# A change to a kernel

A Trainium2 kernel in raw Bass. Each change is traced through the code before it is run; then its result is given, and at the end why.

## The inputs

From the reference program:

~~~python
kernel_name = 'mk_seq_preln_d1_jaxref_r4_02b838'
_drawn_inputs = setup_inputs
def setup_inputs(seed: int=0):
    np.random.seed(seed)
    _w = jnp.asarray
    def _L0_attn_setup():
        import jax, jax.numpy as jnp
        import numpy as np
        NUM_HEADS = 16
        key = jax.random.key(seed)
        ks = jax.random.split(key, 4)
        B, S, D = (2, 512, 256)
        x = jax.random.normal(ks[0], (B, S, D), dtype=jnp.float32)
        W_exp = jax.random.normal(ks[1], (D, 3 * D), dtype=jnp.float32) * (1.0 / np.sqrt(D))
        b_exp = jnp.zeros((3 * D,), dtype=jnp.float32)
        W_comp = jax.random.normal(ks[2], (D, D), dtype=jnp.float32) * (1.0 / np.sqrt(D))
        b_comp = jnp.zeros((D,), dtype=jnp.float32)
        return {'x': x, 'W_exp': W_exp, 'b_exp': b_exp, 'W_comp': W_comp, 'b_comp': b_comp}
    _L0_attn_in = _L0_attn_setup()
    def _L0_ffn_setup():
        import jax, jax.numpy as jnp
        import numpy as np
        DIM = 256
        HIDDEN = 768
        SCALE = 1.0 / 127.0
        def _dequant(w_int, dtype):
            return w_int.astype(dtype) * jnp.asarray(SCALE, dtype)
        key = jax.random.key(seed)
        k_x, k_g, k_u, k_d = jax.random.split(key, 4)
        x = jax.random.normal(k_x, (4, 512, DIM), dtype=jnp.float32)
        w_gate = jax.random.randint(k_g, (HIDDEN, DIM), -127, 128, dtype=jnp.int32)
        w_up = jax.random.randint(k_u, (HIDDEN, DIM), -127, 128, dtype=jnp.int32)
        w_down = jax.random.randint(k_d, (DIM, HIDDEN), -127, 128, dtype=jnp.int32)
        return {'x': x, 'w_gate': w_gate, 'w_up': w_up, 'w_down': w_down}
    _L0_ffn_in = _L0_ffn_setup()
    _d = {'L0_attn_x': _L0_attn_in['x'], 'L0_attn_W_exp': _L0_attn_in['W_exp'], 'L0_attn_b_exp': _L0_attn_in['b_exp'], 'L0_attn_W_comp': _L0_attn_in['W_comp'], 'L0_attn_b_comp': _L0_attn_in['b_comp'], 'L0_ffn_w_gate': _L0_ffn_in['w_gate'], 'L0_ffn_w_up': _L0_ffn_in['w_up'], 'L0_ffn_w_down': _L0_ffn_in['w_down']}
    _x0 = _d['L0_attn_x']
    _d['L0_attn_x'] = jax.random.normal(jax.random.fold_in(jax.random.key(seed), 1), (2, 2048, 256), dtype=_x0.dtype)
    del _x0
    return _d
def setup_inputs(seed=0):
    import zlib
    import numpy as np
    out = dict(_drawn_inputs(seed))
    spreads = {'L0_attn_b_exp': (0.0, 0.1), 'L0_attn_b_comp': (0.0, 0.1)}
    factors = {}
    for name, (base, spread) in spreads.items():
        noise = np.random.default_rng([zlib.crc32(name.encode()), seed]).standard_normal(out[name].shape)
        drawn = base * np.exp(spread * noise) if base else spread * noise
        out[name] = jnp.asarray(drawn.astype(out[name].dtype))
    for name, factor in factors.items():
        out[name] = (out[name] * factor).astype(out[name].dtype)
    return out
~~~

## The kernel

This version passes the check below. Parts that the changes do not touch are left out, as marked.

~~~python
import concourse.bass as bass
from concourse import mybir
from contextlib import ExitStack
# ... lines 4 to 10 stand in the diff
P = 128
B, S, D = 2, 2048, 256
H = 16
HD = D // H
TOK = B * S
FH = 768
EPS = 1e-5
SCALE = HD ** -0.5
W_SCALE = 1.0 / 127.0
CH = 512
NCH = TOK // CH
CT = CH // P
KD = D // P
QKT = 2 * D // P
VB = D * CT // CH
MF = FH // P
QC = S // CH
KT = S // P
UH = 4
UG = H // UH
PAIRS = UH // 2
HALF = 3 * HD
ROWS = PAIRS * HALF
# ... lines 34 to 42 stand in the diff
    return ctx.enter_context(nc.sbuf_tensor(name, shape, dt))
def wait_apart(eng, sem, count, passed):
    eng.wait_ge(sem, count)
    if not isinstance(count, int):
# ... lines 47 to 53 stand in the diff
        w = sbuf(nc, ctx, "w", [P, KD, 3 * D])
        w_hi = sbuf(nc, ctx, "w_hi", [P, KD, 3 * D], F32R)
        w_lo = sbuf(nc, ctx, "w_lo", [P, KD, 3 * D], F32R)
        bqk = sbuf(nc, ctx, "bqk", [P, QKT])
# ... lines 58 to 66 left out
        qk_hi = sbuf(nc, ctx, "qk_hi", [P, QKT, CH], F32R)
        qk_lo = sbuf(nc, ctx, "qk_lo", [P, QKT, CH], F32R)
        vs = sbuf(nc, ctx, "vs", [P, CT, D])
        t_ps = banks(nc, ctx, "xT_ps", KD)
        qk_ps = banks(nc, ctx, "qk_ps", QKT)
        v_ps = banks(nc, ctx, "v_ps", VB)
        w_in, b_in, x_in = sem("w_in"), sem("b_in"), sem("x_in")
        ident_set, ident_made, exponent_set = sem("ident_set"), sem("ident_made"), sem("exponent_set")
        w_hi_done, w_lo_done = sem("w_hi_done"), sem("w_lo_done")
        stats_done, aggr_done, rstd_done, normed = sem("stats_done"), sem("aggr_done"), sem("rstd_done"), sem("normed")
        eps_added, passed = sem("eps_added"), sem("passed")
        turned, xT_hi_done, xT_lo_done = sem("turned"), sem("xT_hi_done"), sem("xT_lo_done")
# ... lines 79 to 84 stand in the diff
            def load_x(n):
                sp.dma_start(xt[:], x[bass.ds(n * CH, CH), :].rearrange("(t p) d -> p t d", p=P)).then_inc(x_in, 16)
            def store(n):
                for m in range(QKT):
                    sp.wait_ge(qk_lo_done, n * QKT + (m + 1 + QKT))
                    for part, half in enumerate((qk_hi, qk_lo)):
                        sp.dma_start(qk_scratch[part, m * P:(m + 1) * P, bass.ds(n * CH, CH)],
                                     half[:, m, :].bitcast(F32)).then_inc(qk_stored[m], 16)
                sp.wait_ge(v_done, n * 2 + (2 + VB))
                sp.dma_start(v_scratch[bass.ds(n * CH, CH), :].rearrange("(t p) d -> p t d", p=P),
                             vs[:]).then_inc(v_stored, 16)
            for m in range(QKT):
                sp.sem_inc(qk_stored[m], FREE)
            sp.sem_inc(v_stored, FREE)
            load_x(0)
            sp.dma_start(w[:], w_exp.rearrange("(k p) n -> p k n", p=P)).then_inc(w_in, 16)
            sp.dma_start(bqk[:], b_exp[0:2 * D].rearrange("(m p) -> p m", p=P),
                         allow_slow_non_contiguous=True).then_inc(b_in, 16)
            sp.dma_start(bv[:], b_exp[2 * D:3 * D].rearrange("(a d) -> a d", a=1).to_broadcast([P, D])).then_inc(b_in, 16)
# ... lines 104 to 116 stand in the diff
        @block.gpsimd
        def _(pool):
            pool.memset(ident[:], 0.0).then_inc(ident_set, 1)
            pool.wait_ge(ident_set, 1)
            pool.affine_select(out=ident[:], in_=ident[:], compare_op=ALU.not_equal, fill=1.0, base=0,
                               pattern=[[-1, P]], channel_multiplier=1).then_inc(ident_made, 1)
            def inverse_deviation(n):
                wait_apart(pool, aggr_done, n * CT + CT, passed)
                pool.tensor_scalar(var_eps[:], meanvar[:, :, 1], EPS, None, ALU.add).then_inc(eps_added, 1)
                pool.wait_ge(eps_added, n + 1)
# ... lines 127 to 134 stand in the diff
                for k in range(KD):
                    act.wait_ge(turned, n * KD + k + 1)
                    act.activation(xT_hi[:, b, k, :], t_ps[k][:], ACT.Copy).then_inc(xT_hi_done, 1)
            def qk_high(n):
                for m in range(QKT):
                    act.wait_ge(qk_full, n * QKT + m + 1)
                    act.wait_ge(qk_stored[m], n * 32 + FREE)
# ... lines 142 to 198 left out
        def _(pe):
# ... lines 200 to 208 left out
            def project_chunk(n, b):
                pe.wait_ge(xT_lo_done, n * KD + KD)
                for m in range(QKT):
                    pe.wait_ge(qk_lo_done, n * QKT + (m + 1))
                    for i, (k, (wx, xx)) in enumerate([(k, t) for k in range(KD) for t in terms]):
                        mm = pe.matmul(qk_ps[m][:], wx[:, k, m * P:(m + 1) * P], xx[:, b, k, :],
                                       start=(i == 0), stop=(i == 3 * KD - 1))
                    mm.then_inc(qk_full, 1)
                for t in range(CT):
                    if t % 2 == 0:
                        pe.wait_ge(v_done, n * 2 + (t // 2 + 1))
                    for i, (k, (wx, xx)) in enumerate([(k, t_) for k in range(KD) for t_ in terms]):
                        mm = pe.matmul(v_ps[t // 2][:, (t % 2) * D:(t % 2 + 1) * D], xx[:, b, k, t * P:(t + 1) * P],
                                       wx[:, k, 2 * D:3 * D], start=(i == 0), stop=(i == 3 * KD - 1))
                    if t % 2:
                        mm.then_inc(v_full, 1)
# ... lines 225 to 227 left out
            with pe.Fori(0, NCH // 2 - 1) as i:
                for b in range(2):
                    turn(i * 2 + b + 1)
                    project_chunk(i * 2 + b, b)
# ... lines 232 to 263 stand in the diff
        max_rows = sbuf(nc, ctx, "max_rows", [2 * UH, 2, CH], F32R)
        ctxT = sbuf(nc, ctx, "ctxT", [P, 2, CH])
        inv_sum = sbuf(nc, ctx, "inv_sum", [P, 2, CT * UH])
        ctx_out = sbuf(nc, ctx, "ctx_out", [P, 2, CT * UH, HD])
        ring = banks(nc, ctx, "ring", RING)
        score_ps = [ctx.enter_context(nc.psum_tensor(f"score_ps{p}", [P, 2, CH], F32)) for p in range(PAIRS)]
        out_ps = banks(nc, ctx, "out_ps", 1)[0]
        room = probs[:].rearrange("p n e q -> p (n e q)")
        WN = MF * D
        w_int = [room[:, 0:WN].bitcast(I32), room[:, WN:2 * WN].bitcast(I32)]
# ... lines 274 to 299 stand in the diff
        def ring_start(s):
# ... lines 301 to 308 stand in the diff
                step(i, 1, False, False)
                step(i + 1, 0, False, False)
            step(UG - 1, 1, False, True)
# ... lines 312 to 336 stand in the diff
                toks = slice(b * S + c * CH, b * S + (c + 1) * CH)
                to = ctx_scratch[toks, bass.ds(i * (UH * HD), UH * HD)].rearrange("(t p) f -> p t f", p=P)
# ... lines 339 to 406 stand in the diff
                    pool.wait_ge(w_rest, w)
                pool.tensor_copy(w_f32, w_int[w % 2]).then_inc(w_cast, 1)
                pool.wait_ge(w_rounded, w + 1)
# ... lines 410 to 415 stand in the diff
                    for r in range(CT):
                        j = before[c] + CT * c + r
                        for pair in range(PAIRS):
                            n = PAIRS * j + pair
                            wait_apart(pool, probs_done, s * (PAIRS * JU) + (n + 1 + SC), passed)
                            at = probs[:, n % PRING, :, P * r:P * (r + 1)]
                            pool.affine_select(out=at, in_=at, compare_op=ALU.is_ge, fill=0.0, base=0,
                                               pattern=[[0, 2], [1, P]], channel_multiplier=-1).then_inc(probs_masked, 1)
            all_steps(pool, step)
        @block.scalar
        def _(act):
            act.sem_inc(probs_done, SC)
            act.sem_inc(out_copied, FREE)
# ... lines 429 to 444 left out
            def step(i, b, first, last):
                s = i * 2 + b
                for c, jj in ORDER:
                    j = before[c] + jj
                    lo = P * max(0, jj - CT * c)
                    for pair in range(PAIRS):
                        n = PAIRS * j + pair
                        act.wait_ge(scores_full, s * (PAIRS * JU) + (n + 1))
                        if pair == 0:
                            act.wait_ge(pv_done, s * JU + (j + 1))
                        act.activation(probs[:, n % PRING, :, lo:CH], score_ps[pair][:, :, lo:CH], ACT.Exp,
                                       scale=SCALE).then_inc(probs_done, 1)
                    if jj == LAG - 1 and not (first and c == 0):
                        copy_out(*((s, c - 1) if c else (s - 1, QC - 1)))
            act.wait_ge(w_turned, 6 * W_BANKS)
            all_steps(act, step)
# ... lines 461 to 485 stand in the diff
                        dve.wait_ge(max_done, m + 1)
                        dve.tensor_scalar(neg_max[:, c % 2, :, 0].bitcast(F32R), row_max[:, c % 2, :], -1.0, None, ALU.mult
                                          ).then_inc(max_hi_done, 1)
                        dve.wait_ge(max_hi_done, m + 1)
                        dve.scalar_tensor_tensor(out=neg_max[:, c % 2, :, 1], in0=row_max[:, c % 2, :], scalar=-1.0,
# ... lines 491 to 502 stand in the diff
                        dve.wait_ge(ctx_stored[c % 2], u * 32 + 16 * (c // 2))
# ... lines 504 to 541 stand in the diff
            def scores(s, b, c, jj, pair):
                n = PAIRS * (before[c] + jj) + pair
# ... lines 544 to 576 stand in the diff
                if r == 0:
                    pe.wait_ge(w_rest if part else w_rounded, w + 1)
                if q >= len(score_banks):
                    pe.wait_ge(w_kept, q - len(score_banks) + 1)
                for a in range(CT):
                    block_ = r * CT + a
# ... lines 583 to 634 stand in the diff
            return ctx.enter_context(nc.semaphore(name))
        gu_hi, gu_lo, wd_hi, wd_lo = weights
# ... lines 637 to 668 left out
        stats_done, aggr_done, rstd_done, normed = sem("stats2_done"), sem("aggr2_done"), sem("rstd2_done"), sem("normed2")
        eps_added, passed = sem("eps2_added"), sem("passed2")
# ... lines 671 to 676 left out
            def load_x(n):
                sp.dma_start(xr[:], x[bass.ds(n * CH, CH), :].rearrange("(t p) d -> p t d", p=P)).then_inc(x_in, 16)
            def store(n):
                sp.wait_ge(res_done, n * 2 + 2)
                sp.dma_start(out[bass.ds(n * CH, CH), :].rearrange("(t p) d -> p t d", p=P), res[:]).then_inc(stored, 16)
# ... lines 682 to 704 left out
            def inverse_deviation(n):
                wait_apart(pool, aggr_done, n * CT + CT, passed)
                pool.tensor_scalar(var_eps[:], meanvar[:, :, 1], EPS, None, ALU.add).then_inc(eps_added, 1)
                pool.wait_ge(eps_added, n + 1)
                pool.tensor_tensor(rstd[:], var_eps[:], minus_half[:], ALU.pow).then_inc(rstd_done, 1)
# ... lines 710 to 829 left out
        def _(pe):
# ... lines 831 to 869 left out
            with pe.Fori(0, NCH - 1) as n:
# ... lines 871 to 877 left out
                turn(n + 1, 1, xn, normed, n * CT + 2 * CT)
# ... lines 879 to 882 left out
def layer(nc, x, w_exp, b_exp, w_comp, b_comp, w_gate, w_up, w_down, out):
    qk_scratch = nc.dram_tensor("qk_scratch", [2, 2 * D, TOK], F32, kind="Internal").ap()
    v_scratch = nc.dram_tensor("v_scratch", [TOK, D], F32, kind="Internal").ap()
    ctx_scratch = nc.dram_tensor("ctx_scratch", [TOK, D], F32, kind="Internal").ap()
    x2d = x.rearrange("b s d -> (b s) d")
    out2d = out.rearrange("b s d -> (b s) d")
    with ExitStack() as ctx:
        ident = sbuf(nc, ctx, "ident", [P, P])
# ... lines 891 to 898 stand in the diff
def kernel(**inputs):
# ... lines 900 to 904 left out
    for name in _INS:
        a = np.ascontiguousarray(inputs[name])
        arrays[f"in_{name}"] = a
        args.append(nc.dram_tensor(f"in_{name}", a.shape, mybir.dt.from_np(a.dtype), kind="ExternalInput").ap())
    args.append(nc.dram_tensor("out_x", (B, S, D), F32, kind="ExternalOutput").ap())
# ... lines 910 to 912 left out
~~~

## The check

Each version is built for the chip and then run in the instruction-level simulator with its race detector on. The run must end, and the outputs must be finite and agree with the reference within bounds. A version can fail by a data race, a semaphore race, a deadlock, NaN or inf, wrong values, a read of memory that it has not written, or a refusal by the build. The simulator fills memory that was never written with NaN and refuses most reads of bytes that still belong to an earlier tile. The race detector takes semaphore waits and drains, with what follows from them, as order. Queue order serves between TensorE's matmuls and transposes, except in the row-tile case below; on another engine it does not order a compute instruction's write after an earlier compute instruction's read, whatever the distance. It also counts as data races, when nothing orders them, two engines on one PSUM bank and 32-partition quadrant, reads included; two matmuls from different row tiles of one tiling mode into one bank and quadrant; and two Pool instructions in which different Q7 cores both read or both write the same 16 partitions, the cores being counted from each operand's start partition. A wait on an engine's compute instruction covers its earlier compute instructions. Most reads of SBUF or PSUM bytes last written under another tensor's name are refused, padding included.

## Change 1, to the kernel above

~~~diff
--- before.py
+++ after.py
@@ -4,7 +4,6 @@
 F32 = mybir.dt.float32
 F32R = mybir.dt.float32r
 I32 = mybir.dt.int32
-BF16 = mybir.dt.bfloat16
 ALU = mybir.AluOpType
 ACT = mybir.ActivationFunctionType
 AX = mybir.AxisListType
@@ -34,9 +33,13 @@
 ROWSM = ROWS + 2
 VW = 32
 JU = sum(CT * (c + 1) for c in range(QC))
+STEPS_BEFORE = [sum(CT * (a + 1) for a in range(c)) for c in range(QC + 1)]
+LEAD = 20
+QK_LOADS, V_LOADS = 12 * 16, CT * 16
 PRING = 8
 RING = 3
-NEG = -3.0e38
+NEG = -1.0e30
+W_FIRST = 12
 HB = 3
 FREE = 1
 def sbuf(nc, ctx, name, shape, dt=F32):
@@ -47,7 +50,29 @@
         eng.sem_inc(passed, 1)
 def banks(nc, ctx, name, n):
     return [ctx.enter_context(nc.psum_tensor(f"{name}{i}", [P, CH], F32)) for i in range(n)]
-def project(nc, x, w_exp, b_exp, qk_scratch, v_scratch, ident, minus_half):
+class Operands:
+    def __init__(self, nc, ctx, b):
+        self.b = b
+        self.q = sbuf(nc, ctx, f"q_sb{b}", [P, UH, S], F32R)
+        self.k = sbuf(nc, ctx, f"k_sb{b}", [P, PAIRS, S], F32R)
+        self.v = sbuf(nc, ctx, f"v_sb{b}", [P, KT, UH, VW])
+        self.loaded = [ctx.enter_context(nc.semaphore(f"loaded{b}_{c}")) for c in range(QC)]
+        self.v_loaded = [ctx.enter_context(nc.semaphore(f"v_loaded{b}_{c}")) for c in range(QC)]
+    def load(self, sp, qk_scratch, v_scratch, g, c):
+        b, here = self.b, slice(c * CH, (c + 1) * CH)
+        toks = slice(b * S + c * CH, b * S + (c + 1) * CH)
+        for r in range(3):
+            for at, part in ((0, (0, 0, 1)[r]), (D, (0, 1, 0)[r])):
+                rows = qk_scratch[part, bass.ds(g * (UH * HD) + at, UH * HD), toks]
+                rows = rows.rearrange("(pair e r) t -> e r pair t", e=2, r=HD)
+                for e in range(2):
+                    to = slice(HALF * e + HD * r, HALF * e + HD * (r + 1))
+                    dst = self.k[to, :, here] if at else self.q[to, e:UH:2, here]
+                    sp.dma_start(dst.bitcast(F32), rows[e]).then_inc(self.loaded[c], 16)
+        for t in range(c * CT, (c + 1) * CT):
+            v = v_scratch[b * S + t * P:b * S + (t + 1) * P, bass.ds(g * (UH * HD), UH * HD)]
+            sp.dma_start(self.v[:, t, :, 0:HD], v.rearrange("p (h d) -> p h d", h=UH)).then_inc(self.v_loaded[c], 16)
+def project(nc, x, w_exp, b_exp, qk_scratch, v_scratch, unit0, ident, minus_half):
     with ExitStack() as ctx:
         def sem(name):
             return ctx.enter_context(nc.semaphore(name))
@@ -79,6 +104,7 @@
         qk_full, qk_hi_done, qk_lo_done = sem("qk_full"), sem("qk_hi_done"), sem("qk_lo_done")
         qk_stored = [sem(f"qk_stored{m}") for m in range(QKT)]
         v_full, v_done, v_stored = sem("v_full"), sem("v_done"), sem("v_stored")
+        q_zero, k_ones, v_zero, v_ones = sem("q_zero0"), sem("k_ones0"), sem("v_zero0"), sem("v_ones0")
         block = ctx.enter_context(nc.Block())
         @block.sync
         def _(sp):
@@ -104,13 +130,26 @@
             for n in range(2):
                 sp.wait_ge(normed, (n + 1) * CT)
                 load_x(n + 1)
-            with sp.Fori(0, NCH - 3) as n:
+            with sp.Fori(0, QC) as n:
                 sp.wait_ge(normed, (n + 3) * CT)
                 load_x(n + 3)
                 store(n)
-            store(NCH - 3)
-            store(NCH - 2)
-            store(NCH - 1)
+            for m in range(QKT):
+                sp.wait_ge(qk_stored[m], QC * 32 + FREE)
+            sp.wait_ge(v_stored, QC * 16 + FREE)
+            sp.wait_ge(q_zero, UH)
+            sp.wait_ge(k_ones, 1)
+            sp.wait_ge(v_ones, 1)
+            sp.wait_ge(normed, (NCH - 1) * CT)
+            load_x(NCH - 1)
+            store(QC)
+            unit0.load(sp, qk_scratch, v_scratch, 0, 0)
+            unit0.load(sp, qk_scratch, v_scratch, 0, 1)
+            store(QC + 1)
+            unit0.load(sp, qk_scratch, v_scratch, 0, 2)
+            store(QC + 2)
+            unit0.load(sp, qk_scratch, v_scratch, 0, 3)
+            store(QC + 3)
             for m in range(QKT):
                 sp.wait_ge(qk_stored[m], NCH * 32 + FREE)
             sp.wait_ge(v_stored, NCH * 16 + FREE)
@@ -127,8 +166,17 @@
                 pool.tensor_tensor(rstd[:], var_eps[:], minus_half[:], ALU.pow).then_inc(rstd_done, 1)
             pool.memset(minus_half[:], -0.5).then_inc(exponent_set, 1)
             pool.wait_ge(exponent_set, 1)
-            with pool.Fori(0, NCH) as n:
+            for n in range(QC):
                 inverse_deviation(n)
+                pool.memset(unit0.q[0:ROWS, n].bitcast(F32), 0.0).then_inc(q_zero, 1)
+                if n == QC - 2:
+                    pool.memset(unit0.v[:], 0.0).then_inc(v_zero, 1)
+            pool.wait_ge(v_zero, 1)
+            pool.memset(unit0.v[:, :, :, HD:HD + 1], 1.0).then_inc(v_ones, 1)
+            pool.wait_ge(q_zero, UH)
+            pool.memset(unit0.k[ROWS:ROWSM].bitcast(F32), 1.0).then_inc(k_ones, 1)
+            with pool.Fori(0, NCH - QC) as n:
+                inverse_deviation(n + QC)
         @block.scalar
         def _(act):
             def xT_high(n, b):
@@ -232,32 +280,45 @@
             turn(NCH - 1)
             project_chunk(NCH - 2, 0)
             project_chunk(NCH - 1, 1)
-def step_events(first, last):
-    events = []
+def maxima_events():
+    steps = []
     for c in range(QC):
-        scores = [("scores", c, t, h, x) for t in range(CT) for h in range(UH) for x in range(c + 1)]
-        for jj in range(CT * (c + 1)):
-            now = [] if last else [scores.pop(0) for _ in range(UH)]
-            if jj == 1 and (c == 0 or not last):
-                now.append(("max_rows", (c - 1) % QC, 1 if c else 0))
-            if jj == 2 and (c > 0 or not first):
-                now.append(("ctx_rows", (c - 1) % QC, 0 if c else -1))
-            events.append(now)
-    return events
-def first_maxima():
-    return [[e for e in now if e[0] == "scores" or (e[0] == "max_rows" and e[1] < QC - 1)]
-            for now in step_events(True, False)]
-def attend(nc, qk_scratch, v_scratch, ctx_scratch, w_gate, w_up, w_down, weights, ident):
+        events = []
+        for t in range(CT):
+            events += [("scores", c, t, (h,), x) for h in range(UH) for x in range(c)]
+            n = {0: UH, 1: 2 if c else 1}.get(t, 1)
+            events += [("scores", c, t, tuple(range(h, h + n)), c) for h in range(0, UH, n)]
+        at = [len(events) * i // (CT * (c + 1)) for i in range(CT * (c + 1) + 1)]
+        steps += [events[lo:hi] for lo, hi in zip(at, at[1:])]
+    return steps
+def ring_events(first, last):
+    maxima = maxima_events()
+    steps = []
+    for i in range(JU):
+        u, a = divmod(i + LEAD, JU)
+        now = [] if last and u else [(u, e) for e in maxima[a]]
+        for c in range(QC):
+            end, start = STEPS_BEFORE[c + 1] + 1, STEPS_BEFORE[c] + 2
+            if a == end % JU and not (last and u - end // JU > 0):
+                now.append((u - end // JU, ("max_rows", c)))
+            if i == start and not (first and c == 0):
+                now.append((0 if c else -1, ("ctx_rows", (c - 1) % QC)))
+        steps.append(now)
+    return steps
+def first_events():
+    maxima = maxima_events()
+    return [[(0, e) for e in maxima[a]] + [(0, ("max_rows", c)) for c in range(QC) if a == STEPS_BEFORE[c + 1] + 1]
+            for a in range(LEAD)]
+def attend(nc, qk_scratch, v_scratch, ctx_scratch, w_gate, w_up, w_down, weights, unit0, ident):
     with ExitStack() as ctx:
         def sem(name):
             return ctx.enter_context(nc.semaphore(name))
         gu_hi, gu_lo, wd_hi, wd_lo = weights
-        q_sb = [sbuf(nc, ctx, f"q_sb{b}", [P, UH, S], F32R) for b in range(B)]
-        k_sb = [sbuf(nc, ctx, f"k_sb{b}", [P, PAIRS, S], F32R) for b in range(B)]
-        v_sb = [sbuf(nc, ctx, f"v_sb{b}", [P, KT, UH, VW]) for b in range(B)]
+        ops = [unit0, Operands(nc, ctx, 1)]
         probs = sbuf(nc, ctx, "probs", [P, PRING, 2, CH])
-        mask = sbuf(nc, ctx, "mask", [P, CH])
-        unread = sbuf(nc, ctx, "unread", [P, RING, CH], BF16)
+        mask = sbuf(nc, ctx, "mask", [P, P])
+        mask_r = sbuf(nc, ctx, "mask_r", [P, P], F32R)
+        ident_r = sbuf(nc, ctx, "ident_r", [P, P], F32R)
         part_max = sbuf(nc, ctx, "part_max", [P, 2, CT * UH, QC])
         row_max = sbuf(nc, ctx, "row_max", [P, 2, CT * UH])
         neg_max = sbuf(nc, ctx, "neg_max", [P, 2, CT * UH, 2])
@@ -274,26 +335,23 @@
         w_f32, w_hi, w_lo = [room[:, (2 + i) * WN:(3 + i) * WN] for i in range(3)]
         W_BANKS = WN // CH
         score_banks = [score_ps[q // 2][:, q % 2, :] for q in range(2 * PAIRS)]
-        q_zero, q_zero_next = sem("q_zero"), sem("q_zero_next")
-        ones_set, v_zero, v_ones_set = sem("ones_set"), sem("v_zero"), sem("v_ones_set")
-        mask_zero, mask_made = sem("mask_zero"), sem("mask_made")
+        q_zero, k_ones, v_zero, v_ones = sem("q_zero1"), sem("k_ones1"), sem("v_zero1"), sem("v_ones1")
+        mask_zero, mask_made, mask_rounded = sem("mask_zero"), sem("mask_made"), sem("mask_rounded")
         w_in = [sem(f"w_in{i}") for i in range(3)]
         w_cast, w_rounded, w_rest, w_turned, w_kept = [sem(n) for n in ("w_cast", "w_rounded", "w_rest", "w_turned", "w_kept")]
-        loaded = [[sem(f"loaded{b}_{c}") for c in range(QC)] for b in range(B)]
-        v_loaded = [[sem(f"v_loaded{b}_{c}") for c in range(QC)] for b in range(B)]
         ring_full, ring_free, passed = sem("ring_full"), sem("ring_free"), sem("passed1")
         max_done, max_hi_done, max_split = sem("max_done"), sem("max_hi_done"), sem("max_split")
         max_loaded = [sem(f"max_loaded{i}") for i in range(2)]
         scores_full, probs_done, probs_masked = sem("scores_full"), sem("probs_done"), sem("probs_masked")
         pv_done, out_copied, inv_done = sem("pv_done"), sem("out_copied"), sem("inv_done")
         ctx_stored = [sem(f"ctx_stored{i}") for i in range(2)]
-        prologue = first_maxima()
+        prologue = first_events()
         before_steps = sum(map(len, prologue))
-        step_len = sum(map(len, step_events(False, False)))
-        last_events = sum(map(len, step_events(False, True)))
-        assert step_len % RING == 0 and sum(map(len, step_events(True, False))) == step_len - 1
+        step_len = sum(map(len, ring_events(False, False)))
+        last_events = sum(map(len, ring_events(False, True)))
+        assert step_len % RING == 0 and sum(map(len, ring_events(True, False))) == step_len - 1
         NDIAG = CT * PAIRS
-        before = [sum(CT * (a + 1) for a in range(c)) for c in range(QC + 1)]
+        before = STEPS_BEFORE
         ORDER = [(c, jj) for c in range(QC) for jj in range(CT * (c + 1))]
         LAG = 2
         SC, PC = PAIRS, PRING // PAIRS
@@ -301,8 +359,10 @@
             if isinstance(s, int) and s == 0:
                 return before_steps
             return s * step_len + (before_steps - 1)
-        def in_step(event, s, first=False, last=False):
-            return ring_start(s) + ([e for now in step_events(first, last) for e in now].index(event) + 1)
+        def slot_base(first):
+            return before_steps if first else before_steps - 1
+        def in_step(unit, event, s, first=False, last=False):
+            return ring_start(s) + ([e for now in ring_events(first, last) for e in now].index((unit, event)) + 1)
         def all_steps(eng, step):
             step(0, 0, True, False)
             with eng.Fori(0, UG - 1) as i:
@@ -312,25 +372,10 @@
         block = ctx.enter_context(nc.Block())
         @block.sync
         def _(sp):
-            def load_qk(g, b, c):
-                toks = slice(b * S + c * CH, b * S + (c + 1) * CH)
-                for r in range(3):
-                    for at, part in ((0, (0, 0, 1)[r]), (D, (0, 1, 0)[r])):
-                        rows = qk_scratch[part, bass.ds(g * (UH * HD) + at, UH * HD), toks]
-                        rows = rows.rearrange("(pair e r) t -> e r pair t", e=2, r=HD)
-                        for e in range(2):
-                            to = slice(HALF * e + HD * r, HALF * e + HD * (r + 1))
-                            dst = k_sb[b][to, :, c * CH:(c + 1) * CH] if at else q_sb[b][to, e:UH:2, c * CH:(c + 1) * CH]
-                            sp.dma_start(dst.bitcast(F32), rows[e]).then_inc(loaded[b][c], 16)
-            def load_v(g, b, c):
-                for t in range(c * CT, (c + 1) * CT):
-                    v = v_scratch[b * S + t * P:b * S + (t + 1) * P, bass.ds(g * (UH * HD), UH * HD)]
-                    sp.dma_start(v_sb[b][:, t, :, 0:HD], v.rearrange("p (h d) -> p h d", h=UH)
-                                 ).then_inc(v_loaded[b][c], 16)
             def place_max(b, c, through):
                 sp.wait_ge(ring_free, through)
                 for h in range(UH):
-                    sp.dma_start(q_sb[b][ROWS:ROWSM, h, c * CH:(c + 1) * CH].bitcast(F32),
+                    sp.dma_start(ops[b].q[ROWS:ROWSM, h, c * CH:(c + 1) * CH].bitcast(F32),
                                  max_rows[2 * h:2 * h + 2, c % 2, :].bitcast(F32)).then_inc(max_loaded[c % 2], 16)
             def store_ctx(i, b, c, through):
                 wait_apart(sp, ring_free, through, passed)
@@ -339,68 +384,42 @@
                 sp.dma_start(to, ctx_out[:, c % 2].rearrange("p (t h) d -> p t (h d)", h=UH)).then_inc(ctx_stored[c % 2], 16)
             def step(i, b, first, last):
                 s = i * 2 + b
-                place_max(b, QC - 1, in_step(("max_rows", QC - 1, 0), s, first, last))
-                if not first:
+                if first:
+                    sp.wait_ge(q_zero, 1)
+                    sp.wait_ge(k_ones, 1)
+                    sp.wait_ge(v_ones, 1)
+                else:
                     if not last:
                         wait_apart(sp, pv_done, s * JU + PC, passed)
-                        load_qk(i + b, 1 - b, QC - 1)
-                        load_v(i + b, 1 - b, QC - 1)
-                    store_ctx(i + (b - 1), 1 - b, QC - 1, in_step(("ctx_rows", QC - 1, -1), s, first, last))
-                for c in range(1, QC):
-                    if not last:
-                        place_max(1 - b, c - 1, in_step(("max_rows", c - 1, 1), s, first, last))
-                    store_ctx(i, b, c - 1, in_step(("ctx_rows", c - 1, 0), s, first, last))
-                if not (isinstance(i, int) and i == UG - 1):
-                    for x in range(QC - 1):
-                        wait_apart(sp, pv_done, s * JU + (before[QC - 1] + CT * (x + 1) + PC), passed)
-                        load_qk(i + 1, b, x)
-                        load_v(i + 1, b, x)
+                chunk = 0
+                for unit, event in (e for now in ring_events(first, last) for e in now):
+                    kind, c = event[0], event[1]
+                    if kind == "max_rows":
+                        place_max(b ^ unit, c, in_step(unit, event, s, first, last))
+                    if kind == "ctx_rows":
+                        store_ctx(i + (b - 1 if unit else 0), b ^ -unit, c, in_step(unit, event, s, first, last))
+                    if kind != "scores" and chunk < QC and not last:
+                        ops[1 - b].load(sp, qk_scratch, v_scratch, i + b, chunk)
+                        chunk += 1
             sp.dma_start(w_int[0].rearrange("p (m d) -> p m d", m=MF), w_gate.rearrange("(m p) d -> p m d", p=P)).then_inc(w_in[0], 16)
             sp.dma_start(w_int[1].rearrange("p (m d) -> p m d", m=MF), w_up.rearrange("(m p) d -> p m d", p=P)).then_inc(w_in[1], 16)
-            sp.wait_ge(q_zero, 2)
-            for c in range(QC):
-                load_qk(0, 0, c)
-            sp.wait_ge(v_ones_set, 1)
-            for c in range(QC):
-                load_v(0, 0, c)
             sp.wait_ge(w_cast, 1)
             sp.dma_start(w_int[0].rearrange("p (k f) -> p k f", k=KD), w_down.rearrange("(k p) f -> p k f", p=P)).then_inc(w_in[2], 16)
-            sp.wait_ge(q_zero_next, 1)
-            sp.wait_ge(v_ones_set, 2)
-            sp.wait_ge(ones_set, 2)
-            for c in range(QC):
-                load_qk(0, 1, c)
-                load_v(0, 1, c)
             flat = [e for now in prologue for e in now]
-            for c in range(QC - 1):
-                place_max(0, c, flat.index(("max_rows", c, 1)) + 1)
-            step(0, 0, True, False)
-            with sp.Fori(0, UG - 2) as i:
-                step(i, 1, False, False)
-                step(i + 1, 0, False, False)
-            step(UG - 2, 1, False, False)
-            step(UG - 1, 0, False, False)
-            step(UG - 1, 1, False, True)
+            for k, (unit, event) in enumerate(flat):
+                if event[0] == "max_rows":
+                    place_max(0, event[1], k + 1)
+            all_steps(sp, step)
             store_ctx(UG - 1, 1, QC - 1, ring_start(2 * UG - 1) + last_events + 1)
             for i in range(2):
                 sp.wait_ge(ctx_stored[i], B * UG * QC * 8)
         @block.gpsimd
         def _(pool):
-            pool.memset(q_sb[0][0:ROWS, 0:2].bitcast(F32), 0.0).then_inc(q_zero, 1)
             pool.memset(mask[:], 0.0).then_inc(mask_zero, 1)
             pool.wait_ge(mask_zero, 1)
-            pool.affine_select(out=mask[:, CH - P:CH], in_=mask[:, CH - P:CH], compare_op=ALU.is_ge, fill=NEG,
+            pool.affine_select(out=mask[:], in_=mask[:], compare_op=ALU.is_ge, fill=NEG,
                                base=0, pattern=[[-1, P]], channel_multiplier=1).then_inc(mask_made, 1)
             pool.wait_ge(mask_made, 1)
-            for b in range(B):
-                pool.memset(v_sb[b][:], 0.0).then_inc(v_zero, 1)
-                pool.wait_ge(v_zero, b + 1)
-                pool.memset(v_sb[b][:, :, :, HD:HD + 1], 1.0).then_inc(v_ones_set, 1)
-                pool.wait_ge(v_ones_set, b + 1)
-                pool.memset(k_sb[b][ROWS:ROWSM].bitcast(F32), 1.0).then_inc(ones_set, 1)
-                pool.wait_ge(ones_set, b + 1)
-            pool.memset(q_sb[1][0:ROWS].bitcast(F32), 0.0).then_inc(q_zero_next, 1)
-            pool.wait_ge(q_zero_next, 1)
             for w in range(3):
                 pool.wait_ge(w_in[w], 16)
                 if w:
@@ -410,6 +429,15 @@
                 if w:
                     pool.wait_ge(w_turned, 2 * W_BANKS * w)
                 pool.tensor_tensor(w_lo, w_f32, w_hi, ALU.subtract).then_inc(w_rest, 1)
+            pool.wait_ge(w_rest, 3)
+            pool.memset(ops[1].q[0:ROWS].bitcast(F32), 0.0).then_inc(q_zero, 1)
+            pool.wait_ge(q_zero, 1)
+            pool.memset(ops[1].k[ROWS:ROWSM].bitcast(F32), 1.0).then_inc(k_ones, 1)
+            pool.wait_ge(k_ones, 1)
+            pool.memset(ops[1].v[:], 0.0).then_inc(v_zero, 1)
+            pool.wait_ge(v_zero, 1)
+            pool.memset(ops[1].v[:, :, :, HD:HD + 1], 1.0).then_inc(v_ones, 1)
+            pool.wait_ge(v_ones, 1)
             def step(i, b, first, last):
                 s = i * 2 + b
                 for c in range(QC):
@@ -461,25 +489,19 @@
             copy_out(2 * UG - 1, QC - 1)
         @block.vector
         def _(dve):
-            def take(event, s, k, start):
+            def take(u, event, k, start):
                 kind, c = event[0], event[1]
-                slot = k % RING
-                bank = ring[slot]
-                if kind == "scores" and event[4] == c:
-                    wait_apart(dve, ring_full, start + 1, passed)
-                else:
-                    dve.wait_ge(ring_full, start + 1)
+                bank = ring[k % RING]
+                dve.wait_ge(ring_full, start + 1)
                 if kind == "scores":
-                    _, _, t, h, x = event
-                    to = part_max[:, c % 2, t * UH + h, x:x + 1]
-                    if x < c:
-                        dve.tensor_reduce(to, bank[:], AX.X, ALU.max).then_inc(ring_free, 1)
-                    else:
-                        n = P * (t + 1)
-                        dve.tensor_tensor_reduce(unread[:, slot, 0:n], bank[:, 0:n], mask[:, CH - n:CH], 1.0, NEG,
-                                                 ALU.add, ALU.max, to).then_inc(ring_free, 1)
-                    if (t, h, x) == (CT - 1, UH - 1, c):
-                        m = (s + 1) * QC + c
+                    _, _, t, heads, x = event
+                    n = P * (t + 1) if x == c else CH
+                    at = t * UH + heads[0]
+                    dve.tensor_reduce(part_max[:, c % 2, at:at + len(heads), x],
+                                      bank[:, 0:len(heads) * n].rearrange("p (h q) -> p h q", q=n), AX.X, ALU.max
+                                      ).then_inc(ring_free, 1)
+                    if (t, heads[-1], x) == (CT - 1, UH - 1, c):
+                        m = u * QC + c
                         dve.wait_ge(ring_free, start + 1)
                         dve.tensor_reduce(row_max[:, c % 2, :], part_max[:, c % 2, :, 0:c + 1], AX.X, ALU.max
                                           ).then_inc(max_done, 1)
@@ -491,12 +513,10 @@
                                                  in1=neg_max[:, c % 2, :, 0], op0=ALU.mult, op1=ALU.subtract
                                                  ).then_inc(max_split, 1)
                 elif kind == "max_rows":
-                    u = s + event[2]
                     if not (isinstance(u, int) and u * QC + c < 2):
                         dve.wait_ge(max_loaded[c % 2], u * 128 + 64 * (c // 2))
                     dve.tensor_copy(max_rows[:, c % 2, :], bank[0:2 * UH, :]).then_inc(ring_free, 1)
                 else:
-                    u = s + event[2]
                     rows = bank[:].rearrange("p (n w) -> p n w", w=VW)
                     dve.reciprocal(inv_sum[:, c % 2], rows[:, :, HD]).then_inc(inv_done, 1)
                     if not (isinstance(u, int) and u * QC + c < 2):
@@ -504,38 +524,43 @@
                     dve.wait_ge(inv_done, u * QC + (c + 1))
                     dve.tensor_tensor(ctx_out[:, c % 2], rows[:, :, 0:HD],
                                       inv_sum[:, c % 2, :, None].to_broadcast([P, CT * UH, HD]), ALU.mult).then_inc(ring_free, 1)
-            dve.memset(q_sb[0][0:ROWS, 2:UH].bitcast(F32), 0.0).then_inc(q_zero, 1)
+            dve.tensor_copy(ident_r[:], ident[:]).then_inc(mask_rounded, 1)
             dve.wait_ge(mask_made, 1)
-            for k, event in enumerate(e for now in prologue for e in now):
-                take(event, -1, k, k)
+            dve.tensor_copy(mask_r[:], mask[:]).then_inc(mask_rounded, 1)
+            for k, (unit, event) in enumerate(e for now in prologue for e in now):
+                take(unit, event, k, k)
             def step(i, b, first, last):
                 s = i * 2 + b
-                for k, event in enumerate(e for now in step_events(first, last) for e in now):
-                    take(event, s, (before_steps if first else 0) + k, ring_start(s) + k)
+                for k, (unit, event) in enumerate(e for now in ring_events(first, last) for e in now):
+                    take(s + unit, event, slot_base(first) + k, ring_start(s) + k)
             all_steps(dve, step)
-            take(("ctx_rows", QC - 1, 0), 2 * UG - 1, last_events, ring_start(2 * UG - 1) + last_events)
+            take(2 * UG - 1, ("ctx_rows", QC - 1), slot_base(False) + last_events, ring_start(2 * UG - 1) + last_events)
         @block.tensor
         def _(pe):
             pe.sem_inc(pv_done, PC)
-            def fill(event, s, k, start):
+            def fill(u, b, event, k, start):
                 kind, c = event[0], event[1]
                 bank = ring[k % RING]
                 if not (isinstance(start, int) and start < RING):
                     pe.wait_ge(ring_free, start - (RING - 1))
                 if kind == "scores":
-                    _, _, t, h, x = event
-                    q, keys = (q_sb[0], k_sb[0]) if isinstance(s, int) and s < 0 else (q_sb[1 - buf[0]], k_sb[1 - buf[0]])
+                    _, _, t, heads, x = event
+                    q, keys = ops[b].q, ops[b].k
                     q_at = c * CH + t * P
                     n = P * (t + 1) if x == c else CH
-                    mm = pe.matmul(bank[:, 0:n], q[0:ROWS, h, q_at:q_at + P], keys[0:ROWS, h // 2, x * CH:x * CH + n],
-                                   start=True, stop=True)
+                    for e, h in enumerate(heads):
+                        mm = pe.matmul(bank[:, e * n:(e + 1) * n], q[0:ROWS, h, q_at:q_at + P],
+                                       keys[0:ROWS, h // 2, x * CH:x * CH + n], start=True, stop=(x < c))
+                        if x == c:
+                            mm = pe.matmul(bank[:, (e + 1) * n - P:(e + 1) * n], ident_r[:], mask_r[:],
+                                           start=False, stop=True, skip_group_check=True)
                 elif kind == "max_rows":
-                    pe.wait_ge(max_split, (s + event[2]) * QC + (c + 1))
+                    pe.wait_ge(max_split, u * QC + (c + 1))
                     for t in range(CT):
                         mm = pe.transpose(bank[0:2 * UH, t * P:(t + 1) * P],
                                           neg_max[:, c % 2, t * UH:(t + 1) * UH, :].rearrange("p h x -> p (h x)"), ident[:])
                 else:
-                    pe.wait_ge(out_copied, (s + event[2]) * QC + (c + 1 + FREE))
+                    pe.wait_ge(out_copied, u * QC + (c + 1 + FREE))
                     for t in range(CT):
                         mm = pe.transpose(bank[:, t * P:(t + 1) * P], ctxT[:, c % 2, t * P:(t + 1) * P], ident[:])
                 mm.then_inc(ring_full, 1)
@@ -544,33 +569,27 @@
                 lo = P * max(0, jj - CT * c)
                 pe.wait_ge(probs_done, s * (PAIRS * JU) + (n - PAIRS + 1 + SC))
                 for e in range(2):
-                    mm = pe.matmul(score_ps[pair][:, e, lo:CH], k_sb[b][0:ROWSM, pair, jj * P:(jj + 1) * P],
-                                   q_sb[b][0:ROWSM, 2 * pair + e, c * CH + lo:(c + 1) * CH], start=True, stop=True)
+                    mm = pe.matmul(score_ps[pair][:, e, lo:CH], ops[b].k[0:ROWSM, pair, jj * P:(jj + 1) * P],
+                                   ops[b].q[0:ROWSM, 2 * pair + e, c * CH + lo:(c + 1) * CH], start=True, stop=True)
                 mm.then_inc(scores_full, 1)
-            def weigh(u, b, c, jj, part):
+            def weigh(u, b, c, jj):
                 j = before[c] + jj
                 diag = jj - CT * c
                 lo = P * max(0, diag)
-                mid = CH
-                cols = (slice(lo, mid), slice(mid, CH))[part]
-                if cols.start == cols.stop:
-                    return
-                if part == 0:
-                    if jj % CT == 0 and diag <= 0 and c == jj // CT:
-                        pe.wait_ge(v_loaded[b][c], loads_of(u, b))
-                    if jj == 0:
-                        pe.wait_ge(out_copied, u * QC + (c + FREE))
-                    if diag >= 0:
-                        pe.wait_ge(probs_masked, u * (QC * NDIAG) + (NDIAG * c + PAIRS * (diag + 1)))
-                    else:
-                        pe.wait_ge(probs_done, u * (PAIRS * JU) + (PAIRS * (j + 1) + SC))
+                if diag == 0:
+                    pe.wait_ge(ops[b].v_loaded[c], loads_of(u, b, V_LOADS))
+                if jj == 0:
+                    pe.wait_ge(out_copied, u * QC + (c + FREE))
+                if diag >= 0:
+                    pe.wait_ge(probs_masked, u * (QC * NDIAG) + (NDIAG * c + PAIRS * (diag + 1)))
+                else:
+                    pe.wait_ge(probs_done, u * (PAIRS * JU) + (PAIRS * (j + 1) + SC))
                 for h in range(UH):
-                    mm = pe.matmul(out_ps[VW * h:VW * (h + 1), cols], v_sb[b][:, jj, h, :],
-                                   probs[:, (PAIRS * j + h // 2) % PRING, h % 2, cols],
-                                   start=(jj == 0 and part == 0), stop=(jj == CT * (c + 1) - 1), skip_group_check=True)
-                if cols.stop == CH:
-                    mm.then_inc(pv_done, 1)
-            def loads_of(u, b, dmas=CT * 16):
+                    mm = pe.matmul(out_ps[VW * h:VW * (h + 1), lo:CH], ops[b].v[:, jj, h, :],
+                                   probs[:, (PAIRS * j + h // 2) % PRING, h % 2, lo:CH],
+                                   start=(jj == 0), stop=(jj == CT * (c + 1) - 1), skip_group_check=True)
+                mm.then_inc(pv_done, 1)
+            def loads_of(u, b, dmas):
                 return u * (dmas // 2) + (dmas // 2) * (2 - b)
             def turn_weights(q):
                 w, part, r = q // (2 * W_BANKS), q // W_BANKS % 2, q % W_BANKS
@@ -583,52 +602,46 @@
                     at = (block_ % MF) * D + (block_ // MF) * P if w < 2 else (block_ % KD) * FH + (block_ // KD) * P
                     mm = pe.transpose(score_banks[q % 4][:, a * P:(a + 1) * P], (w_lo if part else w_hi)[:, at:at + P], ident[:])
                 mm.then_inc(w_turned, 1)
-            buf = [0]
+            pe.wait_ge(mask_rounded, 2)
             k = q = 0
             for (c, jj), now in zip(ORDER, prologue):
                 if jj == 0:
-                    pe.wait_ge(loaded[0][c], 12 * 16)
-                for event in now:
-                    fill(event, -1, k, k)
+                    pe.wait_ge(ops[0].loaded[c], QK_LOADS)
+                for unit, event in now:
+                    fill(0, 0, event, k, k)
                     k += 1
-                    if q < 6 * W_BANKS and k >= 40 + 6 * q:
+                    while q < 6 * W_BANKS and k >= W_FIRST + (before_steps - W_FIRST) * q // (6 * W_BANKS):
                         turn_weights(q)
                         q += 1
             pe.wait_ge(w_kept, 6 * W_BANKS)
             def step(i, b, first, last):
                 s = i * 2 + b
-                buf[0] = b
                 pending = [] if first else [(s - 1, 1 - b, *ORDER[a - LAG]) for a in range(LAG)]
                 k = 0
-                for (c, jj), now in zip(ORDER, step_events(first, last)):
+                def fills(events):
+                    nonlocal k
+                    for unit, event in events:
+                        fill(s + unit, b ^ (unit == 1), event, slot_base(first) + k, ring_start(s) + k)
+                        k += 1
+                for j, ((c, jj), now) in enumerate(zip(ORDER, ring_events(first, last))):
+                    ahead, a = divmod(j + LEAD, JU)
+                    if ORDER[a][1] == 0 and not (last and ahead):
+                        buffer = b ^ ahead
+                        pe.wait_ge(ops[buffer].loaded[ORDER[a][0]], loads_of(s + ahead, buffer, QK_LOADS))
                     if jj == 0:
-                        if not last:
-                            pe.wait_ge(loaded[1 - b][c], loads_of(s + 1, 1 - b, 12 * 16))
                         pe.wait_ge(max_loaded[c % 2], s * 128 + 64 * (c // 2 + 1))
                     pending.append((s, b, c, jj))
-                    weighed = pending.pop(0) if len(pending) > LAG else None
-                    now = list(now)
-                    for pair in range(PAIRS):
-                        scores(s, b, c, jj, pair)
-                        if not last:
-                            fill(now.pop(0), s, (before_steps if first else 0) + k, ring_start(s) + k)
-                            k += 1
-                            if pair == 1:
-                                fill(now.pop(0), s, (before_steps if first else 0) + k, ring_start(s) + k)
-                                k += 1
-                    if weighed:
-                        weigh(*weighed, 0)
-                    if not last:
-                        fill(now.pop(0), s, (before_steps if first else 0) + k, ring_start(s) + k)
-                        k += 1
-                    for event in now:
-                        fill(event, s, (before_steps if first else 0) + k, ring_start(s) + k)
-                        k += 1
+                    scores(s, b, c, jj, 0)
+                    fills(now[0:1])
+                    scores(s, b, c, jj, 1)
+                    fills(now[1:3])
+                    if len(pending) > LAG:
+                        weigh(*pending.pop(0))
+                    fills(now[3:])
             all_steps(pe, step)
             for a in range(LAG):
-                for part in range(2):
-                    weigh(2 * UG - 1, 1, *ORDER[a - LAG], part)
-            fill(("ctx_rows", QC - 1, 0), 2 * UG - 1, last_events, ring_start(2 * UG - 1) + last_events)
+                weigh(2 * UG - 1, 1, *ORDER[a - LAG])
+            fill(2 * UG - 1, 1, ("ctx_rows", QC - 1), slot_base(False) + last_events, ring_start(2 * UG - 1) + last_events)
 def feed(nc, x, w_comp, b_comp, out, ctx_scratch, weights, ident, minus_half):
     with ExitStack() as ctx:
         def sem(name):
@@ -891,8 +904,10 @@
         minus_half = sbuf(nc, ctx, "minus_half", [P, CT])
         weights = (sbuf(nc, ctx, "gu_hi", [P, 2, KD, FH], F32R), sbuf(nc, ctx, "gu_lo", [P, 2, KD, FH], F32R),
                    sbuf(nc, ctx, "wd_hi", [P, MF, D], F32R), sbuf(nc, ctx, "wd_lo", [P, MF, D], F32R))
-        project(nc, x2d, w_exp, b_exp, qk_scratch, v_scratch, ident, minus_half)
-        attend(nc, qk_scratch, v_scratch, ctx_scratch, w_gate, w_up, w_down, weights, ident)
+        with ExitStack() as inner:
+            unit0 = Operands(nc, inner, 0)
+            project(nc, x2d, w_exp, b_exp, qk_scratch, v_scratch, unit0, ident, minus_half)
+            attend(nc, qk_scratch, v_scratch, ctx_scratch, w_gate, w_up, w_down, weights, unit0, ident)
         feed(nc, x2d, w_comp, b_comp, out2d, ctx_scratch, weights, ident, minus_half)
 _INS = ["L0_attn_x", "L0_attn_W_exp", "L0_attn_b_exp", "L0_attn_W_comp", "L0_attn_b_comp",
         "L0_ffn_w_gate", "L0_ffn_w_up", "L0_ffn_w_down"]
~~~

### Trace

1. Hunks in order.
- Constants: `BF16` goes; `LEAD = 20`, `QK_LOADS = 192`, `V_LOADS = 64`, `NEG = -1e30`, `W_FIRST = 12`; `STEPS_BEFORE = [0,4,12,24,40]`, `JU = 40`.
- `Operands`: q, k, v buffers, `loaded`/`v_loaded` semaphores, `load`.
- `project`: new semaphores `q_zero0`, `k_ones0`, `v_zero0`, `v_ones0`; SP loads unit0 between stores; Pool memsets unit0.
- Event lists: `maxima_events`, `ring_events`, `first_events`.
- `attend`: `mask` [P,P], `mask_r`, `ident_r`, `unread` removed; SP step rewritten; Pool sets up `ops[1]`; DVE uses a plain `tensor_reduce`; PE adds the mask by matmul into ring banks; `weigh` simplified.
- `layer`: unit0 lives across `project` and `attend`.

2. SBUF in `project`. Unit0 adds q 32768 + k 16384 + v 8192 = 57344 bytes. Lines 58 to 66 are left out, so no total can be formed. In `attend`, `unread` (3072) goes, `mask` shrinks by 1536, and two 512-byte tensors arrive.

3. SP in `project`. `Fori(0, QC)` loads x3..x6 and stores chunks 0..3. It then waits `qk_stored[m] >= 129` and `v_stored >= 65`. Could a later store fill those counts? `store(QC)` is issued after the waits, so only chunks 0..3 count. Unit0 reads tokens 0..2047, which are those chunks. `load_x(7)` waits `normed >= 28`, the value the old loop gave at n=4.

4. Pool in `project`. The memsets of `q[0:96, n]` for n=0..3 are disjoint and bring `q_zero` to 4. The v ones follow `wait_ge(v_zero, 1)`. The k ones on partitions 96:98 follow `wait_ge(q_zero, UH)`. That wait covers the earlier Pool work, but the v-ones memset is issued after those four memsets and is not covered. Both write partitions 96..111's group. Counted from the start partition, k uses core 0 and v uses core 6 there.

5. Which neighbours does the k memset have? In order: `wait v_zero 1`, v-ones memset over all 128 partitions, `wait q_zero 4`, k memset at partition 96. The `q_zero` wait is on the n=3 q memset, which comes before the v-ones memset. Nothing waits on `v_ones` on Pool before `pool.memset(unit0.k[ROWS:ROWSM]...)`. The check's rule names two Pool instructions in which different Q7 cores both write the same 16 partitions, cores counted from each operand's start. The v-ones memset starts at 0, so core 6 writes partitions 96..111. The k memset starts at 96, so core 0 writes 96..97. No wait lies between them.

6. Is the rule about partitions rather than bytes? The check words it as "the same 16 partitions". The removed block fits that reading: `memset(v ones).then_inc(v_ones_set)`, `pool.wait_ge(v_ones_set, b + 1)`, the k memset, then `pool.wait_ge(ones_set, b + 1)`. Those waits fence instructions on different tensors on both sides of the k memset. The new `attend` setup keeps the fences: `wait_ge(q_zero, 1)` before k and `wait_ge(k_ones, 1)` after it. The Trainium skill, "GPSIMD Engine Reference", states that consecutive Pool instructions are no barrier between the cores. In `project` the fence before k is on the wrong instruction.

7. After the k memset comes `Fori` with `inverse_deviation(n + QC)`. It starts with `wait_apart(pool, aggr_done, ...)`, then writes `var_eps` from partition 0, so core 6 again writes 96..111. `aggr_done` comes from DVE and does not follow from `k_ones`. DVE's chunk-4 statistics depend on x4, whose load comes before SP's `wait_ge(k_ones, 1)`. This is a second unordered pair under the same rule, unless the loop entry orders it, which the printed lines do not show.

8. Event counts. Per t: c=0 gives 1,4,4,4 events, which is 13 (`n = 2 if c else 1` gives 1 for t=1). c=1 gives 16+1+2+4+4 = 27, c=2 gives 43, c=3 gives 59. The total is 142. Adding 4 `max_rows` and 4 `ctx_rows` gives 150, and 150 % 3 = 0. Bank widths: 4×128 and 2×256 both fill 512 columns. In the first step slots run from `before_steps` for 149 events. The next step starts at `before_steps + 149`, which is ≡ `before_steps - 1` mod 3 and matches `slot_base(False)`.

9. `max_rows` placement. a = 5, 13, 25 and 41 % 40 = 1. At i=5 (a=25, u=0) comes c=2 of unit 0. At i=21 (u=1, a=1) comes c=3 of unit 1−1 = 0. At i=25 and i=33 come c=0 and c=1 of unit 1. PE needs c=2 at j=12 and c=3 at j=24, both after placement. `max_loaded[0]` counts: prologue 64, c=2 gives 128, next c=0 gives 192, against `s*128 + 64*(c//2+1)`. These agree.

10. SP loads of `ops[1-b]`. The first four non-score events are at i=2 (ctx), 5, 6, 14, so chunks 0..3 are issued after them. In the first step they are at 5, 6, 14, 21. PE needs chunk 0 at j=20, chunk 1 at j=24 and chunk 2 at j=32. Chunk 3 is needed at j=4 of the next step, and chunk 2's wait at j=12 of that step does not arise since a=32 has jj≠0. For overwrite safety, `pv_done >= s*JU + PC` means 40s weighs are done, which is all of unit s−1, finished at j=1 of step s. Load counts for buffer 1 at u=1: 96+96 = 192. For buffer 0 at u=2: 192+192 = 384. These match one and two loads.

11. PSUM mask add. Head e's `start=True` clears the bank's bits, but the previous head's columns are complete and keep their data. The mask matmul follows its own head's matmul at once and covers columns that matmul has just written, so it accumulates. TensorE queue order serves here, with the same row tile at partition 0. `ident_r` and `mask_r` are written by DVE and PE waits `mask_rounded >= 2`. A masked score of −1e30 stays finite.

12. `v_loaded` is waited at `diag == 0`, the first use of chunk c's keys. Earlier chunks were waited at their own diagonals. `turn_weights` reaches q=17 at `k >= 12 + (before_steps-12)*17//18`, below `before_steps`, so all 18 are issued. The ACT lines for `w_kept` (429 to 444) are left out.

13. Weighing. The attention schedule, counts and banks close on the printed lines. The first fault met is in `project`, after chunk 3's statistics. The v-ones memset and the k-ones memset write partitions 96..97 from cores 6 and 0, with only a `q_zero` wait on an earlier instruction between them. This holds on every schedule, because no chain links `v_ones` to that memset. The `var_eps` write that follows is a second candidate. An SBUF refusal in `project` is possible but cannot be summed. The forecast is a data race reported on Pool.

Verdict before the run: it fails with a data race (chance of passing: 14 in 100).

### Result

The version failed with a data race.

~~~text
RaceCondition: Serialization hazard (Pool instruction with Q7 core 6 writing SBUF partitions 96-111 then Pool instruction with Q7 core 0 writing SBUF partitions 96-111): the earlier instruction is Pool instruction #22 and engine Pool is only synchronized with Pool instructions through #21 when the current instruction issues; two Q7 cores both reading, or both writing, the same 16 SBUF partitions at the same time can corrupt data and hang the Pool engine (seen on trn2 hardware). Make the Pool engine wait for the earlier instruction's completion before it issues the current one.
Earlier instruction:
I-314 :  PL Memset wait:S[v_zero0]>=1 out=[dt.float32@v_sb0_set+16:[[2048, 128], [32, 64]]] mode=Const constant=1065353216  update:S[v_ones0]++1
Current instruction:
I-316 :  PL Memset wait:S[q_zero0]>=4 out=[dt.float32@k_sb0_set+393216:[[4096, 2], [1, 4096]]] mode=Const constant=1065353216  update:S[k_ones0]++1
~~~

## Why change 1 failed

Another version passed the same check. Against the failing version:

~~~diff
--- before.py
+++ after.py
@@ -174,7 +174,9 @@
             pool.wait_ge(v_zero, 1)
             pool.memset(unit0.v[:, :, :, HD:HD + 1], 1.0).then_inc(v_ones, 1)
             pool.wait_ge(q_zero, UH)
+            pool.wait_ge(v_ones, 1)
             pool.memset(unit0.k[ROWS:ROWSM].bitcast(F32), 1.0).then_inc(k_ones, 1)
+            pool.wait_ge(k_ones, 1)
             with pool.Fori(0, NCH - QC) as n:
                 inverse_deviation(n + QC)
         @block.scalar
@@ -550,7 +552,7 @@
                     n = P * (t + 1) if x == c else CH
                     for e, h in enumerate(heads):
                         mm = pe.matmul(bank[:, e * n:(e + 1) * n], q[0:ROWS, h, q_at:q_at + P],
-                                       keys[0:ROWS, h // 2, x * CH:x * CH + n], start=True, stop=(x < c))
+                                       keys[0:ROWS, h // 2, x * CH:x * CH + n], start=True, stop=True)
                         if x == c:
                             mm = pe.matmul(bank[:, (e + 1) * n - P:(e + 1) * n], ident_r[:], mask_r[:],
                                            start=False, stop=True, skip_group_check=True)
~~~

The fault is in the Pool block of `project`. I-314 is `pool.memset(unit0.v[:, :, :, HD:HD + 1], 1.0)`. It starts at partition 0 and spans 128 partitions, so core 6 writes partitions 96-111. I-316 is `pool.memset(unit0.k[ROWS:ROWSM].bitcast(F32), 1.0)`. With `ROWS = 2 * 48 = 96` it starts at partition 96, and the check counts cores from the operand's start, which gives core 0.

The only wait between them is `pool.wait_ge(q_zero, UH)`. It is met by the fourth q memset, issued just before I-314, so Pool is synchronized through #21 while I-314 is #22.

The deciding rule comes from the check and the message: two different cores must not write one 16-partition group without a wait, even in different tensors. The passing kernel fenced its k memset with `pool.wait_ge(v_ones_set, b + 1)` before and `pool.wait_ge(ones_set, b + 1)` after.

The repair's `pool.wait_ge(v_ones, 1)` makes I-316 wait for I-314 to complete. `pool.wait_ge(k_ones, 1)` orders the later `var_eps` write. Both are real ordering, a cure. The third line that differs, `stop=(x < c)` become `stop=True`, is a TensorE matmul in `attend` and cannot order these two Pool memsets; whether the old flag would have failed later is not shown, since the run stopped before it.

The message says such overlap was seen to corrupt data and hang Pool on trn2. The Trainium skill, "GPSIMD Engine Reference", confirms that consecutive Pool instructions are no barrier.

The trace in hindsight. The forecast was right. Step 5 decided it, naming the two memsets and cores 6 and 0, and step 6 read the rule as one about partitions. One sentence of step 5 is too strong: "No wait lies between them" overlooks the `q_zero` wait that the same step lists, and step 13 puts it right with "only a `q_zero` wait". Step 11 did not weigh `stop=(x < c)`, which the passing version changes; no run shown decides whether that was a fault. The event totals 13, 27, 43, 59, the sum 150 and the load counts 192 and 384 recount correctly. The second candidate of step 7, the k memset against the `var_eps` write, was not reported by this run, which stopped at the first hazard; the passing version fences it with `pool.wait_ge(k_ones, 1)`, and no run of a version with only the `v_ones` wait is shown. Steps 2 and 12 rested on left-out lines. The SBUF doubt of steps 2 and 13 is settled, since the version built and ran.

To carry over. When Pool memsets are moved or regrouped and one operand starts at a partition other than 0, check that the Pool queue waits on the semaphore of the instruction directly before it and on its own before the next Pool write. A wait on an earlier instruction's semaphore does not cover one issued after it, even when the tensors differ.
